# A change to a kernel

A Trainium2 kernel in raw Bass. Each change is traced through the code before it is run; then its result is given, and at the end why.

## The inputs

From the reference program:

~~~python
kernel_name = 'mk_conv_seq_d2_conv_nchw256_492b0d'
~~~

The reference program's inputs, by name, type and shape:

~~~text
x: float32 [16, 256, 32, 32]
L0_conv_w_qkv: float32 [768, 256]
L0_conv_w_proj: float32 [256, 256]
L0_conv_b_proj: float32 [256]
L0_conv_g1: float32 [256]
L0_conv_beta1: float32 [256]
L0_conv_g2: float32 [256]
L0_conv_beta2: float32 [256]
L0_conv_w1: float32 [1024, 256]
L0_conv_b1: float32 [1024]
L0_conv_w2: float32 [256, 1024]
L0_conv_b2: float32 [256]
L1_conv_wf: float32 [32, 256]
L1_conv_bf: float32 [32]
L1_conv_wg: float32 [32, 256]
L1_conv_bg: float32 [32]
L1_conv_wh: float32 [32, 256]
L1_conv_bh: float32 [32]
L1_conv_wv: float32 [256, 32]
L1_conv_bv: float32 [256]
L1_conv_gamma: float32 [1]
~~~

## The kernel

This version passes the check below. Parts that the changes do not touch are left out, as marked.

~~~python
from contextlib import ExitStack
import concourse.bass as bass
from concourse import mybir
F32 = mybir.dt.float32
F32R = mybir.dt.float32r
ALU = mybir.AluOpType
ACT = mybir.ActivationFunctionType
AX = mybir.AxisListType
P = 128
DH = 32
HI, LO = 0, 1
NEG = 3 * DH
CH = 512
EPS = 1e-5
DMA = 16
V_G1, V_BETA1, V_G2, V_BETA2, V_BPROJ, V_B1, V_B2, V_BV, V_BF, V_BG, V_BH, V_GAMMA, V_COLS = (
    0, 2, 4, 6, 8, 10, 18, 20, 22, 23, 24, 25, 26)
B_QK, B_V, B_PROJ, B_FFN, B_OUT, B_COLS = 0, 4, 6, 8, 16, 18
def attention_layers(nc, x, wqkv, wproj, w1, w2, wfgh, wv, vecs, out):
    IMGS, C, N = x.shape
    CT = C // P
    KT = N // P
    NCH = N // CH
    HEADS = C // DH
    G = P // DH
    GROUPS = HEADS // G
    HID = w1.shape[1]
    HT = HID // P
    SCALE = float(DH) ** -0.5
    assert (CT, KT, NCH, G, GROUPS, HT) == (2, 8, 2, 4, 2, 8)
def split_evenly(n, parts, i):
    return range(n * i // parts, n * (i + 1) // parts)
class Plan:
    def __init__(self, before, jobs, segments, places, more=True):
        self.jobs, self.segments, self.places, self.more = jobs, segments, places, more
        self.uses = [use for part in segments.values() for use in part]
# ... lines 37 to 39 left out
def attention_layers(nc, x, wqkv, wproj, w1, w2, wfgh, wv, vecs, out):
    IMGS, C, N = x.shape
    CT = C // P
    KT = N // P
    NCH = N // CH
    HEADS = C // DH
    G = P // DH
    GROUPS = HEADS // G
    HID = w1.shape[1]
    HT = HID // P
    SCALE = float(DH) ** -0.5
    assert (CT, KT, NCH, G, GROUPS, HT) == (2, 8, 2, 4, 2, 8)
    STEPS = NCH * KT
    L0_HALVES = GROUPS * STEPS * 2
    HALVES = L0_HALVES + KT
    PV = GROUPS * STEPS + KT
# ... lines 56 to 86 stand in the diff
                  "qk": [(name, n) for name in ("q0", "k0") for n in range(NCH)],
                  "maxima": maxima(0, range(ITEMS)) + [("turn", 0)]}, [0])
    LOOP = Plan(FIRST, LOOP_JOBS, loop_segments(True), [1, 0, 2])
    LAST = Plan(FIRST, [j for j in LOOP_JOBS if j not in NEXT], loop_segments(False), [1, 2], more=False)
    def job_done(pl, it, name):
        return pl.jobs_before + it * NJ + pl.jobs.index(name) + 1
    def uses_up_to(pl, it, use):
        return pl.uses_before + it * len(LOOP.uses) + pl.uses.index(use) + 1
# ... lines 95 to 98 left out
    with ExitStack() as ctx:
        def sb(name, shape, dt=F32):
            return ctx.enter_context(nc.sbuf_tensor(name, shape, dt))
        def sem(name):
            return ctx.enter_context(nc.semaphore(name))
        wqkv_s = sb("wqkv_s", [P, 2, CT, 3 * C], F32R)
        wproj_s = sb("wproj_s", [P, 2, CT, C], F32R)
# ... lines 106 to 110 left out
        vec = sb("vec", [P, V_COLS])
        bias = sb("bias", [P, B_COLS])
        avg = sb("avg", [P, P])
# ... lines 114 to 116 left out
        xin = sb("xin", [P, CT, N])
        y = sb("y", [P, CT, N])
        xc = sb("xc", [P, CT, N])
        sq = sb("sq", [P, CT, N])
# ... lines 121 to 125 left out
        vals1 = sb("vals1", [P, KT, DH])
        pr = sb("pr", [P, 4, 2, CH])
# ... lines 128 to 130 left out
        hid_hi = ks[:, G:2 * G, :].rearrange("p a (b c) -> p (a b) c", c=CH)
        hid_lo = qs[:, G:2 * G, :].rearrange("p a (b c) -> p (a b) c", c=CH)
        q0_stage, k0_stage = xc[:, :, :].bitcast(F32R), y[:, :, :].bitcast(F32R)
        stage1 = act[:, :, :, :].rearrange("p a t n -> p (a t) n")
        f_stack, g_stack = qs[:, G, :], ks[:, G, :]
# ... lines 136 to 141 stand in the diff
        att_o, att_d = lin[:, 2, 0, :], lin[:, 2, 1, :]
        vec_loaded = sem("vec_loaded")
        weights_loaded = sem("weights_loaded")
        consts_zeroed = sem("consts_zeroed")
# ... lines 146 to 150 left out
        x_next_loaded = sem("x_next_loaded")
        x_loaded = sem("x_loaded")
# ... lines 153 to 158 left out
        norm_split = [sem(f"norm_split{k}") for k in range(2)]
        job_ready = sem("job_ready")
        ring_ready = sem("ring_ready")
        ring_read = sem("ring_read")
        qk0_hi = sem("qk0_hi")
# ... lines 164 to 169 left out
        scores_ready = sem("scores_ready")
        exp_done = sem("exp_done")
        pv_done = sem("pv_done")
        vals_ready = sem("vals_ready")
# ... lines 174 to 184 stand in the diff
        hid_split = sem("hid_split")
        y2_ready = sem("y2_ready")
        y2_hi = sem("y2_hi")
        y2_split = sem("y2_split")
        fg_hi = sem("fg_hi")
        fg_stacked = sem("fg_stacked")
        x0_recip = sem("x0_recip")
        x0_ready = sem("x0_ready")
        x0_hi = sem("x0_hi")
        x0_split = sem("x0_split")
        out_ready = sem("out_ready")
# ... lines 196 to 202 stand in the diff
            READ[f"up{i // 4}_{i % 4}"] = (hid_ready, 2 * i + 2, 16)
        READ["q1"], READ["k1"] = (qk1_staged, 1, 2), (qk1_staged, 2, 2)
        READ["f"], READ["g"], READ["h"] = (fg_stacked, 1, 2), (fg_stacked, 2, 2), (vals1_ready, 1, 1)
        def wait_read(eng, pl, it, name):
            signal, value, per_image = READ[name]
# ... lines 208 to 220 stand in the diff
        raw_w1 = xc[:, :, :]
        prf = pr[:, :, :, :].rearrange("p a b c -> p (a b c)")
        raw_w2 = prf[:, 0:HT * C].rearrange("p (t c) -> p t c", c=C)
        raw_proj = prf[:, 2048:2048 + CT * C].rearrange("p (t c) -> p t c", c=C)
# ... lines 225 to 229 left out
        def _(sp):
# ... lines 231 to 249 left out
            def stack1(pl, it, heads):
                sp.wait_ge(qk1_staged, image_next(pl, it) * 2 + 2)
                stack(1, [stage1[:, i, :].bitcast(F32) for i in range(4)], heads)
            def place_negm(pl, it, grp):
                n = ITEMS if grp < 2 else KT
                sp.wait_ge(ring_read, uses_up_to(pl, it, ("turn", grp)))
                row = qs[NEG:NEG + 1, G * grp:G * grp + G, :] if grp < 2 else qs[NEG:NEG + 1, G:G + 1, :]
                sp.dma_start(row.bitcast(F32).rearrange("p a (b c) -> p (a b) c", c=P),
                             negm[0:n, :].bitcast(F32)).then_inc(negm_placed, DMA)
# ... lines 259 to 272 stand in the diff
                             ).then_inc(ones_ready, DMA)
                place_negm(pl, it, 2)
                if pl.more:
                    stack1(pl, it, range(1, G))
                for t in range(CT):
                    if t == CT - 1 and pl.more:
                        sp.wait_ge(job_ready, job_done(pl, it, f"out{t}"))
                        stack1(pl, it, [0])
                    sp.wait_ge(out_ready, it * CT + t + 1)
# ... lines 282 to 288 stand in the diff
            stack1(FIRST, 0, HEAD_ORDER)
            place_negm(FIRST, 0, 0)
            for j in range(G):
                wait_stacked(sp, 0, 0, j)
            with sp.Fori(0, IMGS - 1) as it:
                image(LOOP, it)
            image(LAST, IMGS - 1)
            sp.wait_ge(y_free, 1 + IMGS * CT * DMA)
        @block.gpsimd
        def _(pool):
            nc.gpsimd.memset(avg[:, :], 1.0 / C).then_inc(consts_ready, 1)
# ... lines 300 to 309 left out
        def _(pe):
# ... lines 311 to 332 left out
            def triple(dst, w, cols, src, tok, tiles):
                n_mm = 0
                for t in tiles:
                    for a, b in ((HI, HI), (LO, HI), (HI, LO)):
                        last = pe.matmul(dst, w[:, a, t, cols], src[:, b, t, tok],
                                         start=n_mm == 0, stop=n_mm == 3 * len(tiles) - 1)
                        n_mm += 1
                return last
# ... lines 341 to 354 left out
            def values(half):
                for i in range(4):
                    last = keys_first(pair(f"vals{half}")[:, i // 2, (i % 2) * C:(i % 2) * C + C], nrm, 4 * half + i,
                                      wqkv_s[:, :, :, 2 * C:3 * C])
                last.then_inc(job_ready, 1)
            def ring(pl, it, segment, part=0, parts=1):
                uses = pl.segments[segment]
                for use in [uses[i] for i in split_evenly(len(uses), parts, part)]:
# ... lines 363 to 370 left out
                    if kind == "max":
# ... lines 372 to 379 left out
                        last = pe.matmul(bank, q[:, t * P:t * P + P], k[:, columns(n)], start=True, stop=True)
                    elif kind == "turn":
                        n = ITEMS if use[1] < 2 else KT
                        pe.wait_ge(max_ready, place_no(pl, it, use[1]))
                        last = pe.transpose(bank[0:n, 0:P], mxc[:, 0:n], ident[:, :])
                    elif kind == "mean":
                        _, k, n = use
# ... lines 387 to 400 stand in the diff
                        last = triple(bank, wqkv_s, slice(first, first + P), nrm, columns(use[1]), range(CT))
                    last.then_inc(ring_ready, 1)
            def half_scores(it, idx, cols):
                if idx >= 2:
                    pe.wait_ge(exp_done, it * HALVES + idx - 1)
                for i, (k, kt, q, n) in enumerate(cols):
                    last = pe.matmul(lin[:, idx % 2, i, :], k[0:NEG + 1, kt * P:kt * P + P],
# ... lines 408 to 413 left out
            def step_pv(it, g, s, between=lambda: None):
# ... lines 415 to 417 left out
                if kt == 0 and g + n > 0:
                    pe.wait_ge(den_copied, it * 4 + 2 * g + n)
                    pe.wait_ge(num_copied, it * 4 + 2 * g + n)
                for j in range(G):
                    pe.matmul(att_o[j * DH:j * DH + DH, :], vals[:, kt, (G * g + j) * DH:(G * g + j + 1) * DH],
                              pr[:, (idx + j // 2) % 4, j % 2, :], start=kt == 0, stop=kt == KT - 1)
                between()
                for j in range(G):
# ... lines 426 to 435 stand in the diff
                    last = triple(pair(name)[:, i, :], w1_s, slice(m * P, m * P + P), act, columns(n), range(CT))
                last.then_inc(job_ready, 1)
            def hidden_down(it, n):
                name = f"down{n}"
                for k in range(HT):
                    if k % 2 == 0:
                        pe.wait_ge(hid_split, it * 2 * 4 + n * 4 + k // 2 + 1)
                    for m in range(CT):
                        for i, (a, b) in enumerate(((HI, hid_hi), (LO, hid_hi), (HI, hid_lo))):
                            last = pe.matmul(pair(name)[:, m, :], w2_s[:, a, k, m * P:m * P + P], b[:, k, :],
                                             start=k == 0 and i == 0, stop=k == HT - 1 and i == 2)
                last.then_inc(job_ready, 1)
            def image(pl, it):
                pe.wait_ge(negm_placed, (pl.places_before + it * len(LOOP.places)) * DMA)
                pe.wait_ge(vals_ready, it * 2 + 2)
                for g in range(GROUPS):
                    if g == 1:
                        pe.wait_ge(negm_placed, place_no(pl, it, 1) * DMA)
                    for s in range(STEPS):
                        def beside(part):
                            ring(pl, it, g * STEPS + s, part, 4)
                        for p in range(2):
                            step_scores(it, g, s, p)
                            beside(p)
                        if s > 0:
                            step_pv(it, g, s - 1, lambda: beside(2))
                        else:
# ... lines 463 to 509 stand in the diff
                pe.wait_ge(negm_placed, place_no(pl, it, 2) * DMA)
                for kt in range(KT + 1):
                    if kt < KT:
                        half_scores(it, L0_HALVES + kt, [(g_stack, kt, f_stack, n) for n in range(NCH)])
# ... lines 514 to 525 left out
                for m in range(CT):
                    for n in range(NCH):
                        last = pe.matmul(pair(f"out{m}")[:, n, :], wv_s[:, m * P:m * P + P],
                                         x0s[:, columns(n)], start=True, stop=True)
                    last.then_inc(job_ready, 1)
                wait_read(pe, pl, it, "out1")
            pe.wait_ge(ones_ready, 1)
# ... lines 533 to 540 stand in the diff
            wait_read(pe, FIRST, 0, "k1")
            with pe.Fori(0, IMGS - 1) as it:
                image(LOOP, it)
            image(LAST, IMGS - 1)
        @block.scalar
        def _(sc):
# ... lines 547 to 549 left out
            def norm_square(pl, it, k, n):
                image = image_next(pl, it) if k == 0 else it
                sc.wait_ge(ring_read, uses_up_to(pl, it, ("mean", k, n)))
                nc.scalar.activation(sq[:, :, temps(k, n)], xc[:, :, columns(n)], ACT.Square).then_inc(squared[k], 1)
            def norm_guess(pl, it, k, n):
                image = image_next(pl, it) if k == 0 else it
                var, guess = sq[:, 0, temps(k, n)], sq[:, 1, temps(k, n)]
                sc.wait_ge(ring_read, uses_up_to(pl, it, ("var", k, n)))
                nc.scalar.activation(guess, var, ACT.Ln).then_inc(log_ready[k], 1)
                sc.wait_ge(log_ready[k], image * NCH + n + 1)
                nc.scalar.activation(guess, guess, ACT.Exp, scale=-0.5).then_inc(guess_ready[k], 1)
            def norm_hi(pl, it, k, n):
                image = image_next(pl, it) if k == 0 else it
# ... lines 563 to 575 stand in the diff
                nc.scalar.activation(stage1[:, slot, :], pair(name), ACT.Identity,
                                     bias=bias[:, col:col + 1]).then_inc(qk1_hi, 1)
            def vals_evac(pl, it, half):
                sc.wait_ge(job_ready, job_done(pl, it, f"vals{half}"))
                nc.scalar.copy(vals[:, 4 * half:4 * half + 4, :], pair(f"vals{half}")).then_inc(vals_ready, 1)
            def half_exp(it, idx, scale):
                sc.wait_ge(scores_ready, it * HALVES + idx + 1)
                if 4 <= idx < L0_HALVES:
                    sc.wait_ge(pv_done, it * PV + (idx - 4) // 2 + 1)
                elif idx >= L0_HALVES + 4:
                    sc.wait_ge(pv_done, it * PV + GROUPS * STEPS + idx - 4 - L0_HALVES + 1)
                nc.scalar.activation(pr[:, idx % 4, :, :], lin[:, idx % 2, :, :], ACT.Exp,
                                     scale=scale).then_inc(exp_done, 1)
            def den_copy(it, g, n):
                sc.wait_ge(pv_done, it * PV + (g * NCH + n + 1) * KT)
# ... lines 591 to 596 stand in the diff
                        wait_stacked(sc, it, 1, j)
                sc.wait_ge(quot_ready, it * 4 + 2 * g + n + 1)
                nc.scalar.copy(act[:, HI, g, columns(n)], quot).then_inc(quot_hi, 1)
# ... lines 600 to 663 stand in the diff
                    sc.wait_ge(job_ready, job_done(pl, it, name))
                    nc.scalar.activation(dst[0:3 * DH], pair(name)[0:3 * DH], ACT.Identity,
                                         bias=vec[0:3 * DH, V_BF + i:V_BF + i + 1]).then_inc(fg_hi, 1)
                sc.wait_ge(job_ready, job_done(pl, it, "h"))
# ... lines 668 to 674 left out
                sc.wait_ge(x0_ready, it * NCH + NCH)
                for r in (0, 2):
                    nc.scalar.copy(x0s[r * DH:r * DH + DH, :], x0).then_inc(x0_hi, 1)
            for n in range(NCH):
# ... lines 679 to 686 stand in the diff
            qk1_evac(FIRST, 0, "k1")
            with sc.Fori(0, IMGS - 1) as it:
                image(LOOP, it)
            image(LAST, IMGS - 1)
        @block.vector
        def _(ve):
            V = nc.vector
# ... lines 694 to 727 left out
            def ring(pl, it, segment):
                for use in pl.segments[segment]:
# ... lines 730 to 741 left out
                    elif kind == "turn":
                        n = ITEMS if use[1] < 2 else KT
                        ve.wait_ge(ring_ready, no)
                        if pl is not FIRST:
                            ve.wait_ge(negm_placed, (place_no(pl, it, use[1]) - 1) * DMA)
                        V.tensor_scalar(negm[0:n, :], bank[0:n, 0:P], -1.0, None, ALU.mult).then_inc(ring_read, 1)
                    elif kind == "mean":
# ... lines 749 to 759 stand in the diff
                        ve.wait_ge(qk0_hi, image_next(pl, it) * 4 + (0 if kind == "q0" else 2) + n + 1)
                        V.scalar_tensor_tensor(out=dst[:, 1, columns(n)], in0=bank, scalar=bias[:, col:col + 1],
                                               in1=dst[:, 0, columns(n)].bitcast(F32),
                                               op0=ALU.add, op1=ALU.subtract).then_inc(ring_read, 1)
            def norm_scale(pl, it, k, n):
                image = image_next(pl, it) if k == 0 else it
                a, r = sq[:, 0, temps(k, n)], sq[:, 1, temps(k, n)]
                base = (image * NCH + n) * 3
                ve.wait_ge(guess_ready[k], image * NCH + n + 1)
                V.scalar_tensor_tensor(out=a, in0=a, scalar=-0.5, in1=r, op0=ALU.mult, op1=ALU.mult).then_inc(newton[k], 1)
                ve.wait_ge(newton[k], base + 1)
                V.tensor_tensor(a, a, r, ALU.mult).then_inc(newton[k], 1)
                ve.wait_ge(newton[k], base + 2)
                V.scalar_tensor_tensor(out=a, in0=a, scalar=1.5, in1=r, op0=ALU.add, op1=ALU.mult).then_inc(newton[k], 1)
                ve.wait_ge(newton[k], base + 3)
                for t in range(CT):
                    last = V.tensor_tensor(xc[:, t, columns(n)], xc[:, t, columns(n)], a, ALU.mult)
                last.then_inc(normed[k], 1)
            def norm_lo(pl, it, k, n):
                image = image_next(pl, it) if k == 0 else it
                dst = nrm if k == 0 else act
                ve.wait_ge(normed_hi[k], image * NCH + n + 1)
                V.tensor_tensor(dst[:, LO, :, columns(n)], xc[:, :, columns(n)], dst[:, HI, :, columns(n)].bitcast(F32),
                                ALU.subtract).then_inc(norm_split[k], 1)
            def qk1_lo(pl, it, name):
                i, slot, col = (0, 0, B_QK + 1) if name == "q1" else (1, 2, B_QK + 3)
                ve.wait_ge(qk1_hi, image_next(pl, it) * 2 + i + 1)
                V.scalar_tensor_tensor(out=stage1[:, slot + 1, :], in0=pair(name).rearrange("p a b -> p (a b)"),
                                       scalar=bias[:, col:col + 1], in1=stage1[:, slot, :].bitcast(F32),
                                       op0=ALU.add, op1=ALU.subtract).then_inc(qk1_staged, 1)
            def num_copy(it, g, n):
                ve.wait_ge(pv_done, it * PV + (g * NCH + n + 1) * KT)
# ... lines 792 to 868 stand in the diff
                    rows = slice(row * DH, row * DH + DH)
# ... lines 870 to 878 stand in the diff
                V.reciprocal(sq[0:2 * DH, 0, 0:CH], att_o[2 * DH:4 * DH, :]).then_inc(x0_recip, 1)
                ve.wait_ge(x0_recip, it + 1)
                for n in range(NCH):
# ... lines 882 to 891 left out
            def y2_split_lo(it, n):
                ve.wait_ge(y2_hi, it * NCH + n + 1)
                V.tensor_tensor(act[:, LO, :, columns(n)], y[:, :, columns(n)], act[:, HI, :, columns(n)].bitcast(F32),
                                ALU.subtract).then_inc(y2_split, 1)
# ... lines 896 to 910 left out
def kernel(**inputs):
# ... lines 912 to 917 left out
    def columns(v):
        v = np.tile(v, P // v.size) if v.size < P else v
        return v.reshape(-1, P).T
# ... lines 921 to 935 left out
    args = [nc.dram_tensor(k, v.shape, F32, kind="ExternalInput").ap() for k, v in arrays.items()]
    args.append(nc.dram_tensor("out_y", (imgs, c, hh * ww), F32, kind="ExternalOutput").ap())
# ... lines 938 to 940 left out
~~~

## The check

Each version is built for the chip and then run in the instruction-level simulator with its race detector on. The run must end, and the outputs must be finite and agree with the reference within bounds. A version can fail by a data race, a semaphore race, a deadlock, NaN or inf, wrong values, a read of memory that it has not written, or a refusal by the build. The simulator fills memory that was never written with NaN and refuses most reads of bytes that still belong to an earlier tile.

## Change 1, to the kernel above

~~~diff
--- before.py
+++ after.py
@@ -56,31 +56,37 @@
     ITEMS = G * KT
     STACK = 6 * DMA
     NEXT = ("vals0", "vals1", "q1", "k1")
-    LOOP_JOBS = (["proj0", "vals0", "vals1", "proj1"] + [f"up0_{j}" for j in range(4)] + ["down0"]
+    LOOP_JOBS = (["up0_0", "up0_1", "vals0", "up0_2", "up0_3", "vals1", "down0"]
                  + [f"up1_{j}" for j in range(4)] + ["down1", "f", "g", "h", "q1", "k1", "out0", "out1"])
     PAIR = {name: i % 3 for i, name in enumerate(LOOP_JOBS)}
+    PAIR["out0"], PAIR["out1"] = 1, 2
     NJ = len(LOOP_JOBS)
-    assert NJ % 3 == 0
     def maxima(grp, items):
         return [("max", grp, it, n) for it in items for n in range(NCH)]
     HEAD_ORDER = [1, 2, 3, 0]
-    in_order = [j * KT + t for j in HEAD_ORDER for t in range(KT)]
+    SPREAD = {1: (6, 6, 4, 6, 1, 2, 6, 1, 3, 5, 6, 6, 3, 4, 5, 0), 0: (0, 0, 3, 5, 6, 6, 6, 6, 5, 3, 6, 4, 4, 5, 1, 4)}
+    assert all(sum(counts) == ITEMS * NCH for counts in SPREAD.values())
     def loop_segments(more):
+        maxima1 = maxima(1, [j * KT + t for j in HEAD_ORDER for t in range(KT)])
+        maxima0 = maxima(0, range(ITEMS))
         segments = {}
-        over = STEPS - 2
         for s in range(STEPS):
-            uses = maxima(1, [in_order[i] for i in split_evenly(ITEMS, over, s)]) if s < over else []
-            if s == over:
-                uses.append(("turn", 1))
+            segments[s] = [maxima1.pop(0) for _ in range(SPREAD[1][s])]
+            if s == STEPS - 1:
+                segments[s].append(("turn", 1))
             if more:
-                uses += {4: [("mean", 0, 0)], 5: [("var", 0, 0)], 7: [("mean", 0, 1)], 8: [("var", 0, 1)],
-                         12: [("q0", n) for n in range(NCH)], 13: [("k0", n) for n in range(NCH)]}.get(s, [])
-            segments[s] = uses
+                segments[s] += {2: [("mean", 0, 0)], 3: [("var", 0, 0)], 5: [("mean", 0, 1)], 6: [("var", 0, 1)],
+                                8: [("q0", 0)], 9: [("q0", 1)], 12: [("k0", 0)], 13: [("k0", 1)]}.get(s, [])
         for s in range(STEPS):
-            segments[STEPS + s] = maxima(0, split_evenly(ITEMS, over, s - 2)) if more and s >= 2 else []
-        segments["mean2"] = [("mean", 1, 0)]
-        segments["norm2"] = ([("turn", 0)] if more else []) + [("var", 1, 0), ("mean", 1, 1), ("var", 1, 1)]
-        segments["layer1"] = maxima(2, range(KT)) + [("turn", 2)]
+            segments[STEPS + s] = [maxima0.pop(0) for _ in range(SPREAD[0][s])] if more else []
+            segments[STEPS + s] += {11: [("proj", 0, m) for m in range(CT)], 12: [("mean", 1, 0)],
+                                    13: [("var", 1, 0)]}.get(s, [])
+        segments["turn"] = [("turn", 0)] if more else []
+        segments["proj"] = [("proj", 1, m) for m in range(CT)]
+        segments["mean2"] = [("mean", 1, 1)]
+        segments["var2"] = [("var", 1, 1)]
+        segments["layer1"] = maxima(2, range(KT))
+        segments["turn1"] = [("turn", 2)]
         return segments
     FIRST = Plan(None, list(NEXT),
                  {"mean": [("mean", 0, 0)], "mean, var": [("var", 0, 0), ("mean", 0, 1)], "var": [("var", 0, 1)],
@@ -136,6 +142,7 @@
         x0s = qs[0:3 * DH, G, :]
         den = sq[:, 0, 0:CH]
         quot = sq[:, 1, 0:CH]
+        guess = sq[:, 0, CH:2 * CH]
         x0 = sq[0:DH, 1, :]
         maxp = ctx.enter_context(nc.psum_tensor("maxp", [P, 2, CH], F32))
         lin = ctx.enter_context(nc.psum_tensor("lin", [P, 3, 2, CH], F32))
@@ -174,11 +181,12 @@
         vals1_ready = sem("vals1_ready")
         den_copied = sem("den_copied")
         num_copied = sem("num_copied")
-        recip_ready = sem("recip_ready")
+        den_log = sem("den_log")
+        den_guess = sem("den_guess")
+        recip_step = sem("recip_step")
         quot_ready = sem("quot_ready")
         quot_hi = sem("quot_hi")
         heads_ready = sem("heads_ready")
-        y_ready = sem("y_ready")
         y_free = sem("y_free")
         hid_ready = sem("hid_ready")
         hid_hi_ready = sem("hid_hi_ready")
@@ -196,7 +204,6 @@
         READ = {}
         for w in range(2):
             READ[f"vals{w}"] = (vals_ready, w + 1, 2)
-            READ[f"proj{w}"] = (y_ready, w + 1, NCH)
             READ[f"down{w}"] = (y2_ready, CT * (w + 1), NCH * CT)
             READ[f"out{w}"] = (out_ready, w + 1, CT)
         for i in range(8):
@@ -208,13 +215,16 @@
             eng.wait_ge(signal, (image_next(pl, it) if name in NEXT else it) * per_image + value)
         def wait_pair(eng, pl, it, name):
             before = [j for j in pl.jobs[:pl.jobs.index(name)] if PAIR[j] == PAIR[name]]
-            wait_read(eng, pl, it, before[-1])
+            if before:
+                wait_read(eng, pl, it, before[-1])
         def wait_stacked(eng, image, grp, head):
             eng.wait_ge(head_stacked[grp][head], (image + 1) * STACK)
         def pair(name):
             return lin[:, PAIR[name], :, :]
         def columns(n):
             return slice(n * CH, n * CH + CH)
+        def norm_source(k):
+            return xc if k == 0 else y
         def temps(k, n):
             return columns(1 if k == 0 else 1 - n)
         raw_qkv = y[:, :, 0:3 * C]
@@ -259,14 +269,13 @@
             def image(pl, it):
                 if pl.more:
                     following = x[bass.ds(it + 1, 1), :, :].rearrange("a (t p) n -> p (a t) n", p=P)
-                    sp.wait_ge(y_free, it * CT * DMA + 1)
-                    sp.dma_start(y[:, :, :], following).then_inc(x_next_loaded, DMA)
+                    sp.dma_start(xc[:, :, :], following).then_inc(x_next_loaded, DMA)
                 place_negm(pl, it, 1)
                 if pl.more:
                     sp.wait_ge(num_copied, it * 4 + 2)
                     stack0()
                     place_negm(pl, it, 0)
-                    sp.wait_ge(y_ready, it * NCH + NCH)
+                    sp.wait_ge(norm_split[1], it * NCH + NCH)
                     sp.dma_start(xin[:, :, :], following).then_inc(x_loaded, DMA)
                 sp.wait_ge(job_ready, job_done(pl, it, "down1"))
                 sp.dma_start(ks[NEG:NEG + 1, G:2 * G, :].bitcast(F32), ks[NEG:NEG + 1, 0:G, :].bitcast(F32)
@@ -282,7 +291,7 @@
                     sp.dma_start(out[bass.ds(it, 1), t * P:t * P + P, :].rearrange("a p n -> p (a n)"),
                                  y[:, t, :]).then_inc(y_free, DMA)
             sp.wait_ge(weights_ready, 1)
-            for dst, signal in ((y, x_next_loaded), (xin, x_loaded)):
+            for dst, signal in ((xc, x_next_loaded), (xin, x_loaded)):
                 sp.dma_start(dst[:, :, :], x[0, :, :].rearrange("(t p) n -> p t n", p=P)).then_inc(signal, DMA)
             sp.wait_ge(ring_read, uses_up_to(FIRST, 0, ("k0", NCH - 1)))
             stack0()
@@ -387,14 +396,20 @@
                         if k == 0:
                             pe.wait_ge(x_next_loaded, image * DMA + DMA)
                         else:
-                            pe.wait_ge(y_ready, it * NCH + n + 1)
+                            pe.wait_ge(ring_read, uses_up_to(pl, it, ("proj", n, CT - 1)))
                         for t in range(CT):
-                            last = pe.matmul(bank, avg[:, :], y[:, t, columns(n)], start=t == 0, stop=t == CT - 1)
+                            last = pe.matmul(bank, avg[:, :], norm_source(k)[:, t, columns(n)],
+                                             start=t == 0, stop=t == CT - 1)
                     elif kind == "var":
                         _, k, n = use
                         pe.wait_ge(squared[k], (image if k == 0 else it) * NCH + n + 1)
                         for t in range(CT):
                             last = pe.matmul(bank, avg[:, :], sq[:, t, temps(k, n)], start=t == 0, stop=t == CT - 1)
+                    elif kind == "proj":
+                        _, n, m = use
+                        if m == 0:
+                            pe.wait_ge(heads_ready, it * 4 + 3 + n)
+                        last = triple(bank, wproj_s, slice(m * P, m * P + P), act, columns(n), range(CT))
                     else:
                         first = 0 if kind == "q0" else C
                         pe.wait_ge(norm_split[0], image * NCH + use[1] + 1)
@@ -426,10 +441,6 @@
                     last = pe.matmul(att_d[j * DH:j * DH + DH, :], ones[:, :],
                                      pr[:, (idx + j // 2) % 4, j % 2, :], start=kt == 0, stop=kt == KT - 1)
                 last.then_inc(pv_done, 1)
-            def token_chunk(name, w, src, n):
-                for m in range(CT):
-                    last = triple(pair(name)[:, m, :], w, slice(m * P, m * P + P), src, columns(n), range(CT))
-                last.then_inc(job_ready, 1)
             def hidden_up(name, n, j):
                 for i in range(2):
                     m = 2 * j + i
@@ -463,47 +474,57 @@
                             beside(2)
                         beside(3)
                     step_pv(it, g, STEPS - 1)
-                pe.wait_ge(heads_ready, it * 4 + 3)
+                def up(n, j):
+                    if (n, j) not in ((0, 0), (0, 1)):
+                        wait_pair(pe, pl, it, f"up{n}_{j}")
+                    hidden_up(f"up{n}_{j}", n, j)
                 pe.wait_ge(exp_done, it * HALVES + L0_HALVES)
-                token_chunk("proj0", wproj_s, act, 0)
-                if pl.more:
-                    values(0)
-                ring(pl, it, "mean2")
+                pe.wait_ge(norm_split[1], it * NCH + 1)
+                up(0, 0)
+                up(0, 1)
+                ring(pl, it, "turn")
                 pe.wait_ge(den_copied, it * 4 + 4)
                 pe.wait_ge(num_copied, it * 4 + 4)
                 if pl.more:
+                    values(0)
+                up(0, 2)
+                ring(pl, it, "proj")
+                up(0, 3)
+                ring(pl, it, "mean2")
+                if pl.more:
+                    wait_pair(pe, pl, it, "vals1")
                     values(1)
-                pe.wait_ge(heads_ready, it * 4 + 4)
-                wait_read(pe, pl, it, "proj0")
-                token_chunk("proj1", wproj_s, act, 1)
-                ring(pl, it, "norm2")
-                for n in range(NCH):
-                    pe.wait_ge(norm_split[1], it * NCH + n + 1)
-                    for j in range(4):
-                        name = f"up{n}_{j}"
-                        if pl.more or (n, j) not in ((0, 0), (0, 1)):
-                            wait_pair(pe, pl, it, name)
-                        hidden_up(name, n, j)
-                    wait_pair(pe, pl, it, f"down{n}")
-                    hidden_down(it, n)
+                ring(pl, it, "var2")
+                wait_pair(pe, pl, it, "down0")
+                hidden_down(it, 0)
+                pe.wait_ge(norm_split[1], it * NCH + NCH)
+                for j in range(4):
+                    up(1, j)
+                wait_pair(pe, pl, it, "down1")
+                hidden_down(it, 1)
                 wait_pair(pe, pl, it, "f")
                 wait_pair(pe, pl, it, "g")
                 for n in range(NCH):
                     pe.wait_ge(y2_split, it * NCH + n + 1)
                     projection("f", wfg_s, slice(0, 3 * DH), act, [n])
                     projection("g", wfg_s, slice(3 * DH, 6 * DH), act, [n])
+                pe.wait_ge(fg_stacked, it * 2 + 2)
+                ring(pl, it, "layer1", 0, 4)
                 wait_pair(pe, pl, it, "h")
                 for k in range(KT):
                     last = keys_first(pair("h")[:, 0, k * DH:k * DH + DH], act, k, wh_s)
                 last.then_inc(job_ready, 1)
+                ring(pl, it, "layer1", 1, 4)
                 if pl.more:
                     wait_pair(pe, pl, it, "q1")
                     projection("q1", wqkv_s, slice(P, C), nrm)
-                pe.wait_ge(fg_stacked, it * 2 + 2)
-                ring(pl, it, "layer1")
+                ring(pl, it, "layer1", 2, 4)
                 if pl.more:
                     wait_pair(pe, pl, it, "k1")
                     projection("k1", wqkv_s, slice(C + P, 2 * C), nrm)
+                ring(pl, it, "layer1", 3, 4)
+                ring(pl, it, "turn1")
+                if pl.more:
                     wait_read(pe, pl, it, "k1")
                 wait_read(pe, pl, it, "h")
                 pe.wait_ge(ones_ready, 1 + (it + 1) * DMA)
@@ -533,8 +554,8 @@
             for segment in ("mean", "mean, var", "var", "qk"):
                 ring(FIRST, 0, segment)
             values(0)
+            wait_pair(pe, FIRST, 0, "vals1")
             values(1)
-            wait_pair(pe, FIRST, 0, "q1")
             projection("q1", wqkv_s, slice(P, C), nrm)
             projection("k1", wqkv_s, slice(C + P, 2 * C), nrm)
             ring(FIRST, 0, "maxima")
@@ -563,13 +584,14 @@
                 dst = nrm if k == 0 else act
                 sc.wait_ge(normed[k], image * NCH + n + 1)
                 nc.scalar.copy(dst[:, HI, :, columns(n)], xc[:, :, columns(n)]).then_inc(normed_hi[k], 1)
-            def qk0_evac(pl, it, name):
+            def qk0_evac(pl, it, name, n):
                 dst, col = (q0_stage, B_QK) if name == "q0" else (k0_stage, B_QK + 2)
-                for n in range(NCH):
-                    use = (name, n)
-                    sc.wait_ge(ring_ready, uses_up_to(pl, it, use))
-                    nc.scalar.activation(dst[:, 0, columns(n)], maxp[:, pl.uses.index(use) % 2, :], ACT.Identity,
-                                         bias=bias[:, col:col + 1]).then_inc(qk0_hi, 1)
+                use = (name, n)
+                if name == "k0" and pl is not FIRST:
+                    sc.wait_ge(y_free, it * CT * DMA + 1)
+                sc.wait_ge(ring_ready, uses_up_to(pl, it, use))
+                nc.scalar.activation(dst[:, 0, columns(n)], maxp[:, pl.uses.index(use) % 2, :], ACT.Identity,
+                                     bias=bias[:, col:col + 1]).then_inc(qk0_hi, 1)
             def qk1_evac(pl, it, name):
                 slot, col = (0, B_QK + 1) if name == "q1" else (2, B_QK + 3)
                 sc.wait_ge(job_ready, job_done(pl, it, name))
@@ -591,6 +613,12 @@
                 if g + n > 0:
                     sc.wait_ge(quot_ready, it * 4 + 2 * g + n)
                 nc.scalar.copy(den, att_d).then_inc(den_copied, 1)
+            def den_recip(it, g, n):
+                k = it * 4 + 2 * g + n
+                sc.wait_ge(den_copied, k + 1)
+                nc.scalar.activation(guess, den, ACT.Ln).then_inc(den_log, 1)
+                sc.wait_ge(den_log, k + 1)
+                nc.scalar.activation(guess, guess, ACT.Exp, scale=-1.0).then_inc(den_guess, 1)
             def quot_split(it, g, n):
                 if g + n == 0:
                     for j in range(G):
@@ -600,64 +628,72 @@
             def y2_split_hi(it, n):
                 sc.wait_ge(y2_ready, it * 2 * CT + CT * (n + 1))
                 nc.scalar.copy(act[:, HI, :, columns(n)], y[:, :, columns(n)]).then_inc(y2_hi, 1)
-            def beside(pl, it, s):
-                if s == 4:
-                    norm_square(pl, it, 0, 0)
-                elif s == 5:
-                    norm_guess(pl, it, 0, 0)
-                elif s == 6:
-                    norm_hi(pl, it, 0, 0)
-                elif s == 7:
-                    norm_square(pl, it, 0, 1)
-                elif s == 8:
-                    norm_guess(pl, it, 0, 1)
-                elif s == 9:
-                    norm_hi(pl, it, 0, 1)
-                elif s == 12:
-                    qk0_evac(pl, it, "q0")
-                elif s == 13:
-                    qk0_evac(pl, it, "k0")
+            def beside(pl, it, s, at):
+                when = (s, at)
+                if pl.more:
+                    for n in range(NCH):
+                        if when == (3 + 3 * n, 1):
+                            norm_square(pl, it, 0, n)
+                        elif when == (4 + 3 * n, 1):
+                            norm_guess(pl, it, 0, n)
+                        elif when == (5 + 3 * n, 1):
+                            norm_hi(pl, it, 0, n)
+                        elif when == (9 + n, 0):
+                            qk0_evac(pl, it, "q0", n)
+                        elif when == (13 + n, 0):
+                            qk0_evac(pl, it, "k0", n)
+                for (g, n), copy_at, guess_at, split_at in (((0, 0), KT, KT + 3, KT + 5),
+                                                            ((0, 1), STEPS, STEPS + 1, STEPS + 3),
+                                                            ((1, 0), STEPS + KT, STEPS + KT + 1, STEPS + KT + 2)):
+                    if when == (copy_at, 2):
+                        den_copy(it, g, n)
+                    elif when == (guess_at, 1):
+                        den_recip(it, g, n)
+                    elif when == (split_at, 1):
+                        quot_split(it, g, n)
+                if when == (STEPS + 13, 1):
+                    norm_square(pl, it, 1, 0)
+                elif when == (STEPS + 14, 1):
+                    norm_guess(pl, it, 1, 0)
+                elif when == (STEPS + 15, 1):
+                    norm_hi(pl, it, 1, 0)
+            def hidden(pl, it, i):
+                n, j = i // 4, i % 4
+                hid32 = pr[:, j, :, :]
+                sc.wait_ge(job_ready, job_done(pl, it, f"up{n}_{j}"))
+                if i >= 4:
+                    sc.wait_ge(hid_split, it * 8 + i - 3)
+                for e in range(2):
+                    nc.scalar.activation(hid32[:, e, :], pair(f"up{n}_{j}")[:, e, :],
+                                         ACT.Relu, bias=bias[:, B_FFN + 2 * j + e:B_FFN + 2 * j + e + 1]
+                                         ).then_inc(hid_ready, 1)
+                sc.wait_ge(hid_ready, it * 16 + 2 * i + 2)
+                if i == 4:
+                    sc.wait_ge(job_ready, job_done(pl, it, "down0"))
+                nc.scalar.copy(hid_hi[:, 2 * j:2 * j + 2, :], hid32).then_inc(hid_hi_ready, 1)
             def image(pl, it):
-                for g in range(GROUPS):
-                    for s in range(STEPS):
-                        for p in range(2):
-                            half_exp(it, (g * STEPS + s) * 2 + p, SCALE)
-                        if g == 0 and pl.more:
-                            beside(pl, it, s)
-                        if s == 0 and g > 0:
-                            den_copy(it, g - 1, 1)
-                        if s == 6 and g > 0:
-                            quot_split(it, g - 1, 1)
-                        if s == KT:
-                            den_copy(it, g, 0)
-                        if s == STEPS - 2:
-                            quot_split(it, g, 0)
+                for s in range(GROUPS * STEPS):
+                    beside(pl, it, s, 0)
+                    half_exp(it, 2 * s, SCALE)
+                    beside(pl, it, s, 1)
+                    half_exp(it, 2 * s + 1, SCALE)
+                    beside(pl, it, s, 2)
                 den_copy(it, 1, 1)
+                den_recip(it, 1, 1)
+                hidden(pl, it, 0)
+                quot_split(it, 1, 1)
+                hidden(pl, it, 1)
                 if pl.more:
                     vals_evac(pl, it, 0)
-                norm_square(pl, it, 1, 0)
+                hidden(pl, it, 2)
+                hidden(pl, it, 3)
+                norm_square(pl, it, 1, 1)
                 if pl.more:
                     vals_evac(pl, it, 1)
-                quot_split(it, 1, 1)
-                norm_guess(pl, it, 1, 0)
-                norm_square(pl, it, 1, 1)
-                norm_hi(pl, it, 1, 0)
                 norm_guess(pl, it, 1, 1)
                 norm_hi(pl, it, 1, 1)
-                for i in range(NCH * 4):
-                    n, j = i // 4, i % 4
-                    hid32 = pr[:, j, :, :]
-                    sc.wait_ge(job_ready, job_done(pl, it, f"up{n}_{j}"))
-                    if i >= 4:
-                        sc.wait_ge(hid_split, it * 8 + i - 3)
-                    for e in range(2):
-                        nc.scalar.activation(hid32[:, e, :], pair(f"up{n}_{j}")[:, e, :],
-                                             ACT.Relu, bias=bias[:, B_FFN + 2 * j + e:B_FFN + 2 * j + e + 1]
-                                             ).then_inc(hid_ready, 1)
-                    sc.wait_ge(hid_ready, it * 16 + 2 * i + 2)
-                    if i == 4:
-                        sc.wait_ge(job_ready, job_done(pl, it, "down0"))
-                    nc.scalar.copy(hid_hi[:, 2 * j:2 * j + 2, :], hid32).then_inc(hid_hi_ready, 1)
+                for i in range(4, 8):
+                    hidden(pl, it, i)
                 y2_split_hi(it, 0)
                 y2_split_hi(it, 1)
                 for i, (name, dst) in enumerate((("f", f_stack), ("g", g_stack))):
@@ -679,8 +715,9 @@
                 norm_square(FIRST, 0, 0, n)
                 norm_guess(FIRST, 0, 0, n)
                 norm_hi(FIRST, 0, 0, n)
-            qk0_evac(FIRST, 0, "q0")
-            qk0_evac(FIRST, 0, "k0")
+            for name in ("q0", "k0"):
+                for n in range(NCH):
+                    qk0_evac(FIRST, 0, name, n)
             vals_evac(FIRST, 0, 0)
             vals_evac(FIRST, 0, 1)
             qk1_evac(FIRST, 0, "q1")
@@ -749,11 +786,24 @@
                         n = use[2]
                         ve.wait_ge(ring_ready, no)
                         for t in range(CT):
-                            last = V.tensor_tensor(xc[:, t, columns(n)], y[:, t, columns(n)], bank, ALU.subtract)
+                            last = V.tensor_tensor(xc[:, t, columns(n)], norm_source(use[1])[:, t, columns(n)], bank,
+                                                   ALU.subtract)
                         last.then_inc(ring_read, 1)
                     elif kind == "var":
                         ve.wait_ge(ring_ready, no)
                         V.tensor_scalar(sq[:, 0, temps(*use[1:])], bank, EPS, None, ALU.add).then_inc(ring_read, 1)
+                    elif kind == "proj":
+                        _, n, m = use
+                        if n == 0 and m == 0:
+                            if pl.more:
+                                for j in range(G):
+                                    wait_stacked(ve, it + 1, 0, j)
+                            ve.wait_ge(y_free, it * CT * DMA + 1)
+                            ve.wait_ge(x_loaded, it * DMA + DMA)
+                        ve.wait_ge(ring_ready, no)
+                        V.scalar_tensor_tensor(out=y[:, m, columns(n)], in0=bank,
+                                               scalar=bias[:, B_PROJ + m:B_PROJ + m + 1], in1=xin[:, m, columns(n)],
+                                               op0=ALU.add, op1=ALU.add).then_inc(ring_read, 1)
                     else:
                         n = use[1]
                         dst, col = (q0_stage, B_QK) if kind == "q0" else (k0_stage, B_QK + 2)
@@ -792,77 +842,73 @@
                 if g + n > 0:
                     ve.wait_ge(heads_ready, it * 4 + 2 * g + n)
                 V.tensor_copy(quot, att_o).then_inc(num_copied, 1)
-            def recip(it, g, n, parts):
-                ve.wait_ge(den_copied, it * 4 + 2 * g + n + 1)
-                for q in parts:
-                    V.reciprocal(den[:, q * P:q * P + P], den[:, q * P:q * P + P]).then_inc(recip_ready, 1)
             def quotient(it, g, n):
                 k = it * 4 + 2 * g + n
-                ve.wait_ge(recip_ready, 4 * k + 4)
-                ve.wait_ge(num_copied, k + 1)
-                V.tensor_tensor(quot, quot, den, ALU.mult).then_inc(quot_ready, 1)
+                ve.wait_ge(den_guess, k + 1)
+                V.tensor_tensor(den, den, guess, ALU.mult).then_inc(recip_step, 1)
+                ve.wait_ge(recip_step, 2 * k + 1)
+                V.scalar_tensor_tensor(out=den, in0=den, scalar=-2.0, in1=guess, op0=ALU.add,
+                                       op1=ALU.mult).then_inc(recip_step, 1)
+                ve.wait_ge(recip_step, 2 * k + 2)
+                V.scalar_tensor_tensor(out=quot, in0=quot, scalar=-1.0, in1=den, op0=ALU.mult,
+                                       op1=ALU.mult).then_inc(quot_ready, 1)
             def quotient_lo(it, g, n):
                 ve.wait_ge(quot_hi, it * 4 + 2 * g + n + 1)
                 V.tensor_tensor(act[:, LO, g, columns(n)], quot, act[:, HI, g, columns(n)].bitcast(F32),
                                 ALU.subtract).then_inc(heads_ready, 1)
-            def quotient_steps(it, g, n, at):
-                if at == 0:
-                    num_copy(it, g, n)
-                elif at <= 4:
-                    recip(it, g, n, [at - 1])
-                elif at == 5:
-                    quotient(it, g, n)
-                elif at == 7:
-                    quotient_lo(it, g, n)
-            def residual(pl, it, n):
-                ve.wait_ge(job_ready, job_done(pl, it, f"proj{n}"))
+            def after_step(pl, it, s):
+                if pl.more:
+                    for n in range(NCH):
+                        if s == 4 + 3 * n:
+                            norm_scale(pl, it, 0, n)
+                        elif s == 5 + 3 * n:
+                            norm_lo(pl, it, 0, n)
+                for (g, n), copy_at, quotient_at, lo_at in (((0, 0), KT, KT + 4, KT + 5),
+                                                            ((0, 1), STEPS, STEPS + 2, STEPS + 3),
+                                                            ((1, 0), STEPS + KT, STEPS + KT + 1, STEPS + KT + 2)):
+                    if s == copy_at:
+                        num_copy(it, g, n)
+                    elif s == quotient_at:
+                        quotient(it, g, n)
+                    elif s == lo_at:
+                        quotient_lo(it, g, n)
+                if s == STEPS + 14:
+                    norm_scale(pl, it, 1, 0)
+                elif s == STEPS + 15:
+                    norm_lo(pl, it, 1, 0)
+            def hidden_lo(it, i):
+                j = i % 4
+                ve.wait_ge(hid_hi_ready, it * 8 + i + 1)
+                V.tensor_tensor(hid_lo[:, 2 * j:2 * j + 2, :], pr[:, j, :, :],
+                                hid_hi[:, 2 * j:2 * j + 2, :].bitcast(F32), ALU.subtract).then_inc(hid_split, 1)
+            def feed_forward_sum(pl, it, n):
+                ve.wait_ge(job_ready, job_done(pl, it, f"down{n}"))
                 for m in range(CT):
-                    last = V.scalar_tensor_tensor(out=y[:, m, columns(n)], in0=pair(f"proj{n}")[:, m, :],
-                                                  scalar=bias[:, B_PROJ + m:B_PROJ + m + 1], in1=xin[:, m, columns(n)],
-                                                  op0=ALU.add, op1=ALU.add)
-                last.then_inc(y_ready, 1)
+                    V.scalar_tensor_tensor(out=y[:, m, columns(n)], in0=pair(f"down{n}")[:, m, :],
+                                           scalar=vec[:, V_B2 + m:V_B2 + m + 1], in1=y[:, m, columns(n)],
+                                           op0=ALU.add, op1=ALU.add).then_inc(y2_ready, 1)
             def image(pl, it):
-                for g in range(GROUPS):
-                    for s in range(STEPS):
-                        ring(pl, it, g * STEPS + s)
-                        if g == 0 and pl.more:
-                            if s in (6, 9):
-                                norm_scale(pl, it, 0, 0 if s == 6 else 1)
-                            elif s in (7, 10):
-                                norm_lo(pl, it, 0, 0 if s == 7 else 1)
-                        if s < KT and g > 0:
-                            quotient_steps(it, g - 1, 1, s)
-                        elif s >= KT:
-                            quotient_steps(it, g, 0, s - KT)
+                for s in range(GROUPS * STEPS):
+                    ring(pl, it, s)
+                    after_step(pl, it, s)
                 num_copy(it, 1, 1)
-                if pl.more:
-                    for j in range(G):
-                        wait_stacked(ve, it + 1, 0, j)
-                ve.wait_ge(y_free, it * CT * DMA + 1)
-                ve.wait_ge(x_loaded, it * DMA + DMA)
-                residual(pl, it, 0)
+                ring(pl, it, "turn")
+                quotient(it, 1, 1)
+                hidden_lo(it, 0)
+                quotient_lo(it, 1, 1)
+                hidden_lo(it, 1)
+                ring(pl, it, "proj")
+                hidden_lo(it, 2)
                 ring(pl, it, "mean2")
-                recip(it, 1, 1, range(4))
-                quotient(it, 1, 1)
-                quotient_lo(it, 1, 1)
-                residual(pl, it, 1)
-                ring(pl, it, "norm2")
-                norm_scale(pl, it, 1, 0)
-                norm_lo(pl, it, 1, 0)
+                hidden_lo(it, 3)
+                ring(pl, it, "var2")
                 norm_scale(pl, it, 1, 1)
                 norm_lo(pl, it, 1, 1)
-                for n in range(NCH):
-                    for j in range(4):
-                        ve.wait_ge(hid_hi_ready, it * 8 + 4 * n + j + 1)
-                        V.tensor_tensor(hid_lo[:, 2 * j:2 * j + 2, :], pr[:, j, :, :],
-                                        hid_hi[:, 2 * j:2 * j + 2, :].bitcast(F32), ALU.subtract).then_inc(hid_split, 1)
-                    if n == 1:
-                        y2_split_lo(it, 0)
-                    ve.wait_ge(job_ready, job_done(pl, it, f"down{n}"))
-                    for m in range(CT):
-                        V.scalar_tensor_tensor(out=y[:, m, columns(n)], in0=pair(f"down{n}")[:, m, :],
-                                               scalar=vec[:, V_B2 + m:V_B2 + m + 1], in1=y[:, m, columns(n)],
-                                               op0=ALU.add, op1=ALU.add).then_inc(y2_ready, 1)
+                feed_forward_sum(pl, it, 0)
+                for i in range(4, 8):
+                    hidden_lo(it, i)
+                y2_split_lo(it, 0)
+                feed_forward_sum(pl, it, 1)
                 y2_split_lo(it, 1)
                 for i, (name, dst, row, col) in enumerate((("f", f_stack, 1, V_BF), ("g", g_stack, 2, V_BG))):
                     ve.wait_ge(fg_hi, it * 2 + i + 1)
@@ -870,9 +916,10 @@
                     V.scalar_tensor_tensor(out=dst[rows], in0=pair(name)[rows].rearrange("p a b -> p (a b)"),
                                            scalar=vec[rows, col:col + 1], in1=dst[rows].bitcast(F32),
                                            op0=ALU.add, op1=ALU.subtract).then_inc(fg_stacked, 1)
+                ring(pl, it, "layer1")
                 if pl.more:
                     qk1_lo(pl, it, "q1")
-                ring(pl, it, "layer1")
+                ring(pl, it, "turn1")
                 if pl.more:
                     qk1_lo(pl, it, "k1")
                 ve.wait_ge(pv_done, it * PV + PV)
~~~

### Trace

1. Hunks, in order.
- Job list: proj jobs dropped, NJ 21→19, `PAIR` renumbered, out0/out1 pinned to pairs 1, 2. `SPREAD` and new ring segments.
- `guess` aliases `sq[:, 0, CH:2*CH]`. New semaphores den_log, den_guess, recip_step; recip_ready and y_ready removed.
- READ for proj removed; `wait_pair` allows an empty list; `norm_source`.
- SP loads the next x into xc rather than y, with no y_free wait; xin waits on norm_split[1].
- PE: mean from `norm_source`, ring kind "proj", reordered tail, FIRST wait moved.
- ScalarE: qk0_evac per chunk with a y_free wait, den_recip, new beside, hidden().
- VectorE: mean in place, proj, Newton quotient, after_step, reordered tail.

2. Spread totals. SPREAD[1] runs 6,12,16,22,23,25,31,32,35,40,46,52,55,59,64,64; SPREAD[0] ends 54,59,60,64. Both equal ITEMS*NCH = 64, so the assertion holds.

3. Ring order. PE and VectorE both walk 0..31, turn, proj, mean2, var2, layer1, turn1, which is the dict order behind `pl.uses`. LOOP has 73+64+4+1+2+1+1+16+1 = 163 uses. Could the odd count break bank parity between images? The old total was 73+64+1+4+17 = 159, also odd, so parity at the boundary is unchanged; the line choosing the bank is left out. Every tuple is unique, so `uses.index` is unambiguous.

4. PSUM pairs. PAIR is up0_0 0, up0_1 1, vals0 2, up0_2 0, up0_3 1, vals1 2, down0 0, up1_0 1, up1_1 2, up1_2 0, up1_3 1, down1 2, f 0, g 1, h 2, q1 0, k1 1. PE issues jobs in exactly this order, so job_ready counts match. up0_0 and up0_1 take the score pairs after `exp_done ... L0_HALVES`. vals0 takes the attention pair 2 after den_copied and num_copied reach it*4+4. up0_2 waits hid_ready 2, up0_3 waits 4, down0 waits 6 (up0_2), up1_0 waits 8. In LAST, up1_1 has an empty predecessor list, but the den/num waits stand outside `if pl.more`. In FIRST, vals1 shares pair 2 with vals0 and now has its own `wait_pair`. All pairs close.

5. Is xc free when SP loads x(it+1) at image start? Its last DMA readers are the q0_stage stacks of image it-1. VectorE's proj ran `wait_stacked(ve, it + 1, 0, j)` there, and SP waited `out_ready` of that image, so the stack is finished transitively. Norm reads of xc (k=1) precede the `up1` jobs, hence out_ready too. For image 0, SP's `wait_stacked(sp, 0, 0, j)` closes it. At start-up xc is raw_w1: SP waits weights_ready 1, whose increment is left out.

6. In-place mean. PE reads xc chunk n, then VectorE writes the same chunk after ring_ready; chunk 1 is untouched. q0_stage then overwrites xc chunk n only after PE's `norm_split[0]` wait for that chunk, so norm_lo(n) is done.

7. k0_stage is y. Could ScalarE overwrite y under the previous output DMA? `sc.wait_ge(y_free, it * CT * DMA + 1)` demands both DMAs, 32 per image, plus 1; VectorE's low half follows via qk0_hi. The source of the +1 is left out, but proj's wait uses the same total. proj rewrites y only after the stacks are in. SP's stack0 follows num_copied it*4+2, issued by VectorE at step 16, after k0's ring segment 13.

8. The sq sharing. temps(0,n) is columns 1, the same bytes as guess. The k=0 norms end with norm_scale at VectorE step 7, which ScalarE's norm_hi at (8,1) waited for; the first guess write is at (11,1). k=1, n=0 also uses columns 1: its square at (29,1) waits for the mean, which VectorE issues after quotient(1,0) at step 25. den_recip(1,1) writes guess after norm_hi(1,0) at (31,1) has waited `normed`, so norm_scale has read it. k=1, n=1 uses columns 0, den and quot: its square waits for mean(1,1), which VectorE issues after quotient_lo(1,1). Within an image, successive guesses are ordered because den_copy waits quot_ready k.

9. Quotient values. den·g, then (a−2)·g = −1/den after a Newton step, then (−quot)·(that) = quot/den: the sign is right. den is a sum of positive exponentials, so Ln is finite. The explicit num_copied wait is gone. The Trainium skill's VectorE page says same-engine read-after-write needs a semaphore. Here num_copy precedes two VectorE instructions whose recip_step increments are awaited on an in-order queue before quot is read, so the needed wait is present.

10. act. Heads write `act[:, :, g, columns(n)]`; proj 0 reads columns 0 at step 27 after heads_ready it*4+3, which is (1,0). norm_hi(1,0) overwrites columns 0 at (31,1), behind proj's ring_read, mean and var. quotient(1,1) touches columns 1 only, and proj 1 reads that before norm 1 rewrites it.

11. Deadlock in the steps. Trip 2–5: mean in PE step 2, square (3,1), var at PE step 3's last part, guess (4,1), scale step 4, hi (5,1): each wait points backwards. Middle: q0,0 is issued at the end of PE step 8; VectorE ring(8) waits for ScalarE at (9,0), whose last earlier demand is pv_done 8 from PE step 8. Then num_copy follows ring(8), and PE's pv(8) in step 9 waits on it. Steps 12–14: ring(12) needs (13,0); quotient follows; quot_split at (13,1) needs it; PE half 27 follows half 26. No loop. Step 27: PE waits (1,0) lo from VectorE step 26, while VectorE's proj waits for SP's stack0, issued before SP's turn-0 wait.

12. Deadlock in the tail. ScalarE: den_copy, den_recip, hidden0, quot_split, hidden1, vals0, hidden2, hidden3, square, vals1, guess. VectorE: num_copy, turn, quotient, lo0, quotient_lo, lo1, proj, lo2, mean2, lo3, var2. PE: up00, up01, turn, vals0, up02, proj, up03, mean2, vals1, var2, down0. proj needs quotient_lo, which needs quot_split and up00; mean2 needs VectorE's proj, placed before lo2; var2 needs square, which needs mean2. The layer1 parts around h, q1 and k1 wait on fg_stacked, already reached, and VectorE's qk1_lo comes after them. Nothing circular is visible.

13. Hidden buffers. hidden(0) writes pr after job up0_0, which PE issues after the last step_pv. hid_hi reuse at i = 4 waits down0; hid_lo(4) follows feed_forward_sum(0), which waits down0 too. PE's down0 counts hid_split 1..4 unchanged. q1's evacuation into act follows job q1, behind h on PE.

14. Legality. proj's VectorE instruction has a single PSUM input (bank) with xin and a bias column from SBUF, writing fp32 SBUF. den_recip and the quotient stay in SBUF.

15. No printed line yields a fault. The riskiest access is the unguarded xc DMA at image start, closed by SP's out_ready wait plus VectorE's wait_stacked; the residual doubt is the unseen weights_ready increment for raw_w1. Second is guess over the norm scratch, closed by norm_hi's `normed` wait. The forecast is a pass.

Verdict before the run: it passes the check (chance of passing: 77 in 100).

### Result

The version passed the check.

## Why change 1 passed

A near version failed with a data race:

~~~text
PsumBankConflict: PSUM bank conflict (core 0): Activation READ(lin) and the earlier PE WRITE(lin) both use PSUM bank 6, partitions 0-31, and nothing orders them: the earlier instruction is PE instruction #99 and engine Activation is only synchronized with PE instructions through #90.
Prior Instruction I-381 :  PE Matmult out=[dt.float32@lin_set+2304:[[3072, 128], [1, 256]]] in=[dt.float32r@wqkv_s_set+2048:[[3072, 128], [1, 256]], dt.float32r@nrm_set+640:[[4096, 128], [1, 128]]] start_tensor_calc=False stop_tensor_calc=False tile_size=(128, 128) tile_position=(0, 0) 
[cut]
~~~

From that version to this one:

~~~diff
--- before.py
+++ after.py
@@ -268,4 +268,7 @@
                              negm[0:n, :].bitcast(F32)).then_inc(negm_placed, DMA)
             def image(pl, it):
+                if pl.more:
+                    following = x[bass.ds(it + 1, 1), :, :].rearrange("a (t p) n -> p (a t) n", p=P)
+                    sp.dma_start(xc[:, :, :], following).then_inc(x_next_loaded, DMA)
                 place_negm(pl, it, 1)
                 if pl.more:
@@ -273,7 +276,5 @@
                     stack0()
                     place_negm(pl, it, 0)
-                    following = x[bass.ds(it + 1, 1), :, :].rearrange("a (t p) n -> p (a t) n", p=P)
                     sp.wait_ge(norm_split[1], it * NCH + NCH)
-                    sp.dma_start(xc[:, :, :], following).then_inc(x_next_loaded, DMA)
                     sp.dma_start(xin[:, :, :], following).then_inc(x_loaded, DMA)
                 sp.wait_ge(job_ready, job_done(pl, it, "down1"))
@@ -297,4 +298,6 @@
             stack1(FIRST, 0, HEAD_ORDER)
             place_negm(FIRST, 0, 0)
+            for j in range(G):
+                wait_stacked(sp, 0, 0, j)
             with sp.Fori(0, IMGS - 1) as it:
                 image(LOOP, it)
@@ -552,6 +555,6 @@
                 ring(FIRST, 0, segment)
             values(0)
+            wait_pair(pe, FIRST, 0, "vals1")
             values(1)
-            wait_pair(pe, FIRST, 0, "q1")
             projection("q1", wqkv_s, slice(P, C), nrm)
             projection("k1", wqkv_s, slice(C + P, 2 * C), nrm)
~~~

The change renumbers `PAIR` by index modulo 3, so `vals0` (index 2) and `vals1` (index 5) now both get pair 2, and `q1` (15) gets pair 0. Before, they had 1, 2 and 2, which is why the old prologue needed a wait only before `q1`.

In the prologue PE issues `values(0)` and `values(1)` back to back, so the second may overwrite a pair that `vals_evac` is still reading. The passing version calls `wait_pair(pe, FIRST, 0, "vals1")` between them. Its last earlier job on pair 2 is `vals0`, so PE waits for `vals_ready` 1.

The near version kept `wait_pair(pe, FIRST, 0, "q1")` after `values(1)`. No earlier FIRST job has pair 0, so `if before:` makes it wait for nothing. The message fits. `lin` starts after `maxp`'s two banks, so offset 2304 = 2048 + 256 is pair 2, bank 6. `nrm_set+640` is token tile 5, read by `values(1)` at i = 1. The reader is likely `vals_evac` of half 0, since the message names only an Activation READ of `lin`.

The rule is the message's: nothing orders two engines on one bank. The PSUM skill page agrees and says a chip raises an error. The earlier `xc` load and its `wait_stacked` also differ, but the message does not concern them.

The trace in hindsight. The forecast was right. Step 4 decided it: "`vals1` shares pair 2 with `vals0` and now has its own `wait_pair`" names the wait that the near version lacked. The recounts agree: 21 to 19 jobs, 64 maxima per spread, 163 against 159 ring uses, and the pair list.

Step 15 ranked the `xc` load as the riskiest access; the shown failure lies at step 4's place instead. Step 3 (the line that chooses the ring bank), step 5 (the increment of `weights_ready`) and step 7 (the source of the +1 on `y_free`) rested on left-out lines. The pass settles those doubts for the simulator.

To carry over. When a change renumbers which PSUM pair each job uses, recompute the pairs for every job list, the prologue included, and check that each reuse still has a wait that resolves to the previous reader. A helper that skips an empty list can make a kept wait do nothing.
